# A change to a kernel

A Trainium2 kernel in raw Bass. Each change is traced through the code before it is run; then its result is given, and at the end why.

## The kernel

This version passes the check below. Parts that the changes do not touch are left out, as marked.

~~~python
import concourse.bass as bass
from concourse import mybir
from contextlib import ExitStack
P = 128
def bass_gnn_then_routed_ffn(
    nc: bass.Bass,
    x: bass.AP,
    src: bass.AP,
    dst: bass.AP,
    edge_weight: bass.AP,
    gnn_W1: bass.AP,
    gnn_b1: bass.AP,
# ... lines 13 to 21 left out
):
    f32, i32, i16 = mybir.dt.float32, mybir.dt.int32, mybir.dt.int16
    ALU, ACT, AX = mybir.AluOpType, mybir.ActivationFunctionType, mybir.AxisListType
    N, C = x.shape
    E = dst.shape[0]
    HID = ffn_W1.shape[1]
# ... lines 28 to 37 stand in the diff
    NH = NG // HALF
    NB = -(-N // P)
# ... lines 40 to 45 stand in the diff
    HA = (NB - LATE) // 2
    CLEAR = AGG * 17 // 32
    GCH = -(-NG // P)
    AHEAD = 4
    TBL = NG + AHEAD * HALF
    FULL_ROWS = E // GE
    LAST_EDGES = E - FULL_ROWS * GE
    FIRST_GATHERS = [max(1, -(-(E - (NG - 1 - u) * GE) // P)) if E < (NG - u) * GE else T for u in range(HALF)]
    FEWER = [T - n for n in FIRST_GATHERS] + [0] * HALF
    BODY = (GCH - 1) * P
    TAILG = NG - BODY
    NT = NB + NX - 1
    QB = 4
    RING = 2 * QB
    LB = 7
    PAY = HID + C
    FAR = float(NT * P)
    PG = P + NX
    PERB = 512 // PG
    FUSED = 2 * PERB
    EPS = 1e-5
    PACK = 14
    KWIN = (N - 1) // W
    LNT = 7
    LNR = LNT * P
# ... lines 71 to 81 stand in the diff
    pay_d = nc.dram_tensor("pay_scratch", [NPAD, PAY], f32, kind="Internal").ap()
    ctx = ExitStack()
    with ctx:
        def sb(name, shape, dt=f32):
            return ctx.enter_context(nc.sbuf_tensor(name, shape, dt))
        def ps(name, shape):
            return ctx.enter_context(nc.psum_tensor(name, shape, f32))
        def sem(name):
# ... lines 90 to 102 stand in the diff
        wg1 = sb("wg1", [P, KC, C])
        wg2 = sb("wg2", [P, KC, C])
        w1 = sb("w1", [P, KC, HID])
        identg = sb("identg", [P, KH, PG])
        b1col = sb("b1col", [P, KH])
        brow = sb("brow", [P, 2 * C + NX])
        zb = sb("zb", [P, C])
        ident = sb("ident", [P, P])
# ... lines 111 to 113 left out
        zeros = sb("zeros", [P, KC, P])
        stage = sb("stage", [P, KC, P])
# ... lines 116 to 118 left out
        HT = work[:, 0:HID].rearrange("p (k n) -> p k n", k=KH)
# ... lines 120 to 150 left out
        iota_p = sb("iota_p", [P, P])
        iota_w, tnum = iota_p[:, 0:W], iota_p[:, 0:NT]
# ... lines 153 to 163 left out
        def gvec(n, dt=f32):
            v = flat[:, 6 * RW + n * GCH:6 * RW + (n + 1) * GCH]
            return v if dt is f32 else v.bitcast(dt)
# ... lines 167 to 174 left out
        wdk = flat[:, 0:NX * KH * C].rearrange("p (k xc) -> p k xc", k=KH)
        o1 = NX * KH * C
        bd = flat[:, o1:o1 + NX * C]
        o2 = o1 + NX * C
# ... lines 179 to 181 left out
        lane_is = flat[:, o3:o3 + 2 * LB * P].rearrange("p (s b n) -> p s b n", s=2, b=LB)
        o4 = o3 + 2 * LB * P
        in_tile = work[:, 0:2 * LB * NT].rearrange("p (s b n) -> p s b n", s=2, b=LB)
        tile_is = flat[:, o4:o4 + 2 * LB * NT].rearrange("p (s b n) -> p s b n", s=2, b=LB)
        HTx = work[:, 0:2 * HID].rearrange("p (b k n) -> p b k n", b=2, k=KH)
        assert KC == 2 and max(o3 + QB * PAY, o4 + 2 * LB * NT) <= KC * AGG and 6 * RW + 8 * GCH <= KC * AGG
        assert 8 * GCH * P <= 16 * C and 7 * NB * NX + 16 * NB <= SLOTS * T * C
        pA = ps("pA", [P, 2, 512])
        pZ = ps("pZ", [P, 512])
# ... lines 191 to 205 stand in the diff
        s_const = sem("constants_ready")
        NCONST = 10 + sum(n > 0 for n in FEWER)
        s_rows_clear = sem("edge_rows_padded")
        s_rows = [sem(f"edge_rows_loaded_{n}") for n in ("src", "dst", "weight")]
        s_w = sem("weights_loaded")
        s_tchain = sem("dve_table_step")
        s_float = sem("edge_rows_float")
        s_rel = sem("edge_rows_relative")
        s_tT = sem("table_transposed")
        s_tcopied = sem("table_copied")
        s_gvec = sem("group_vectors_ready")
# ... lines 217 to 233 left out
        s_aggclear = sem("aggT_cleared")
        s_blkclear = sem("aggT_block_cleared")
        s_idx = [sem(f"indices_staged_{l}") for l in range(2)]
# ... lines 237 to 242 stand in the diff
        s_ovadd = [sem(f"overflow_added_{l}") for l in range(2)]
        s_ovc = [sem(f"overflow_window_moved_{l}") for l in range(2)]
        s_stage = [sem(f"block_staged_{l}") for l in range(2)]
# ... lines 246 to 298 left out
        def need(eng, semaphore, value):
            if isinstance(value, int) and value < 1:
                return
            eng.wait_ge(semaphore, value)
        def hold(eng, semaphore, value):
            if isinstance(value, int) and value < 1:
                return
            eng.wait_ge(semaphore, value)
            if not isinstance(value, int):
                eng.sem_inc(s_held[eng.engine], 1)
        class Steps:
            def __init__(self, eng, semaphore):
                self.eng, self.sem, self.base, self.n = eng, semaphore, 0, 0
            def then(self, ins, own=False):
                self.n += 1
                ins.then_inc(self.sem, 1)
                (hold if own else need)(self.eng, self.sem, self.base + self.n)
# ... lines 316 to 340 left out
        def _(sp):
            tables = ((rsrc_i, src, s_rows[0]), (rdst_i, dst, s_rows[1]), (rwgt, edge_weight, s_rows[2]))
            def body(to, frm, done):
                sp.dma_start(to[:, 0:GCH - 1, :],
                             frm[0:BODY * GE].rearrange("(c p e) -> p c e", p=P, e=GE)).then_inc(done, 16)
            def tail(to, frm, done):
                sp.dma_start(to[0:FULL_ROWS - BODY, GCH - 1, :],
                             frm[BODY * GE:FULL_ROWS * GE].rearrange("(p e) -> p e", e=GE)).then_inc(done, 16)
                sp.dma_start(to[FULL_ROWS - BODY:FULL_ROWS - BODY + 1, GCH - 1, 0:LAST_EDGES],
                             frm[FULL_ROWS * GE:E].rearrange("(a e) -> a e", a=1)).then_inc(done, 16)
# ... lines 351 to 357 left out
            for to, frm in ((wg1, gnn_W1), (wg2, gnn_W2), (w1, ffn_W1),
                            (identg[:, :, P:PG], ffn_Wg)):
                sp.dma_start(to[:, :, :], frm.rearrange("(k p) n -> p k n", p=P)).then_inc(s_w, 16)
# ... lines 361 to 369 left out
            with sp.Fori(0, NB) as b:
                sp.wait_ge(s_elu[0], b + 3)
                sp.dma_start(h1_d[block_of(b), :], hout).then_inc(s_h1st, 16)
# ... lines 373 to 407 left out
            sp.dma_start(bd, ffn_bd.rearrange("x (a c) -> a (x c)", a=1).to_broadcast([P, NX * C])).then_inc(s_wd, 16)
# ... lines 409 to 414 left out
        def _(pool):
            pool.memset(rdst_i[0:TAILG, GCH - 1, :], N - 1).then_inc(s_rows_clear, 1)
            pool.memset(rsrc_i[0:TAILG, GCH - 1, :], 0).then_inc(s_rows_clear, 1)
            pool.memset(rwgt[0:TAILG, GCH - 1, :], 0.0).then_inc(s_rows_clear, 1)
# ... lines 419 to 427 left out
            for t in (tdst, twgt, tsrc):
                pool.memset(t[:, :, NG:TBL], 0.0).then_inc(s_tbl_clear, 1)
# ... lines 430 to 434 left out
            for u in range(HALF):
                if FEWER[u]:
                    pool.memset(rows[:, u, FIRST_GATHERS[u]:T, :], 0.0).then_inc(s_const, 1)
            def gathers(layer, source, h, quarter, first=False):
                half = quarter % 2
                for u in range(HALF):
                    s = half * HALF + u
                    if u == 0:
                        hold(pool, s_idx[layer], h + 1)
                    hold(pool, s_mm[layer], HALF * h + u + 1)
                    for t in range(FIRST_GATHERS[u] if first else T):
                        at = idx[:, quarter, u, t:t + 1]
                        pool.indirect_dma_start(rows[:, s, t, :], None, source,
                                                bass.IndirectOffsetOnAxis(at, 0))\
                            .then_inc(s_gath[layer][s], 16)
            def halves(layer, source, low, high):
                for h in range(low, high):
                    gathers(layer, source, h, h % 4)
            def rounds(layer, source, low, high):
                with pool.Fori(low // 4, high // 4) as r:
# ... lines 455 to 473 stand in the diff
                hold(pool, s_ids, t + 1)
                pool.indirect_dma_start(payx[:, q, :], None, pay_d,
                                        bass.IndirectOffsetOnAxis(ids[:, r:r + 1], 0)).then_inc(s_pg[q], 16)
# ... lines 477 to 479 left out
            def scatter(t, q, r):
                hold(pool, s_o, t + 3)
# ... lines 482 to 499 left out
        def _(act):
            def copy_table(n):
                c = n % GCH
                cnt = P if c < GCH - 1 else TAILG
# ... lines 504 to 510 stand in the diff
               .then_inc(s_aggclear, 1)
            for n in range(3 * GCH):
                copy_table(n)
            act.wait_ge(s_const, NCONST)
            act.wait_ge(s_grow, 1)
# ... lines 516 to 521 stand in the diff
                act.activation(stage[:, :, :], aggT[:, :, block_of(j)],
                               ACT.Copy).then_inc(s_stage[layer], 1)
            def exponent(layer, j):
# ... lines 525 to 529 left out
            def tick1(j, h):
# ... lines 531 to 533 left out
                if flows(0, j):
                    hold(act, s_stage[0], j + 2)
                    act.activation(aggT[:, :, block_of(j)], zeros[:, :, :], ACT.Copy).then_inc(s_blkclear, 1)
            def tick2(j, h):
# ... lines 538 to 549 left out
                act.activation(payh[:, FUSED * P:], pT[:, C:C + (KH - FUSED) * P], ACT.Copy).then_inc(s_payc, 1)
# ... lines 551 to 556 left out
            def chunk_rows(c):
                at = c * LNR - ((c + 3) >> 4) * LNSHORT - ((c + 2) >> 4) * LNR
                return bass.ds(at if isinstance(c, int) else nc.s_assert_within(
                    at, 0, N - LNR, skip_runtime_bounds_check_because="the last chunk ends at the last row"), LNR)
            def load_chunk(c, buf):
                act.dma_start(xc[buf], x[chunk_rows(c), :].rearrange("(p t) f -> p t f", t=LNT)).then_inc(s_xin, 16)
            def row_root(pair, s):
                act.wait_ge(s_var, pair + 1)
                act.activation(std[:, s:s + 2, :], mv[:, s:s + 2, :, 1], ACT.Sqrt, bias=epsc[:, :]).then_inc(s_std, 1)
            def row_normalise(pair, s):
                act.wait_ge(s_nmr, pair + 1)
                for n in range(2):
                    for t in range(T):
                        last = act.activation(rows[:, s + n, t, :], rows[:, s + n, t, :], ACT.Identity,
                                              bias=nmr[:, s + n, t:t + 1], scale=rstd[:, s + n, t:t + 1])
                    last.then_inc(s_na, 1)
# ... lines 573 to 575 left out
            def chunk_normalise(c, buf):
                act.wait_ge(s_xnmr, c + 1)
                for t in range(LNT):
                    last = act.activation(xc[buf][:, t, :], xc[buf][:, t, :], ACT.Identity,
                                          bias=xnmr[:, t:t + 1], scale=xrstd[:, t:t + 1])
                last.then_inc(s_xna, 1)
            def chunk_store(c, buf):
                hold(act, s_xna, c + 1)
                act.dma_start(xn_d[chunk_rows(c), :].rearrange("(p t) f -> p t f", t=LNT), xc[buf])\
# ... lines 585 to 609 stand in the diff
            for half in range(2):
                raw_half(RAWI - 1, half, False)
            act.wait_ge(s_xin, 16 * (LNC + 1))
            act.preload_act_table(ACT.Exp)
            for layer in range(2):
# ... lines 615 to 620 stand in the diff
                ticks(act, start, end, lambda j: (tick1, tick2)[layer](j, NH))
                if layer == 0:
                    tick1(NB, None)
            act.wait_ge(s_dlog, 1)
            act.activation(gate(1)[:, LATE:, :], gate(0)[:, LATE:, :], ACT.Exp).then_inc(s_gexp, 1)
# ... lines 626 to 630 left out
            act.activation(gate(1)[:, 0:LATE, :], gate(0)[:, 0:LATE, :], ACT.Exp).then_inc(s_gexp, 1)
            NUM = per_node(12)
            for c in range(NB // LB):
# ... lines 634 to 641 left out
            act.activation(stage[0:NB, 0, :], pG, ACT.Copy).then_inc(s_gTc, 1)
            def copy_half(t, b2):
                act.wait_ge(s_eT, t + 1)
                act.wait_ge(s_y, t + 1)
                act.activation(HTx[:, b2, 0:KH // 2, :],
                               (pB, pC)[b2][:, 0:512].rearrange("p (k n) -> p k n", k=KH // 2),
                               ACT.Copy).then_inc(s_eTa, 1)
# ... lines 649 to 653 left out
        def _(dve):
# ... lines 655 to 657 left out
            v.memset(aggT[:, 1, 0:CLEAR], 0.0).then_inc(s_aggclear, 1)
            def stage_idx(layer, h, at):
                to = idx[:, bass.ds(at, 1), :, :].rearrange("p a g t -> p (a g) t")
                v.tensor_copy(to, tsrc[:, :, bass.ds(h * HALF, HALF)].rearrange("p t g -> p g t"))\
                 .then_inc(s_idx[layer], 1)
            def tables():
                parts = ((P, slice(0, GCH - 1)), (TAILG, slice(GCH - 1, GCH)))
                dve.wait_ge(s_rows[0], 3 * 16)
                for n, c in parts:
                    v.tensor_copy(rsrc[0:n, c, :], rsrc_i[0:n, c, :]).then_inc(s_float, 1)
                dve.wait_ge(s_rows[1], 3 * 16)
# ... lines 669 to 675 stand in the diff
                dve.wait_ge(s_tcopied, GCH)
                dve.wait_ge(s_tbl_clear, 3)
                for at in range(AHEAD):
                    stage_idx(0, at, at)
                for c in range(GCH):
                    n = P if c < GCH - 1 else TAILG
                    v.tensor_scalar(rrel[0:n, c, :], rdst[0:n, c, :], LO[0:n, c:c + 1], None, ALU.subtract)\
# ... lines 683 to 697 stand in the diff
            dve.wait_ge(s_grow, 1)
            LOr, HIr, NVf, INC, STA = grow(1, i32), grow(0), grow(2), grow(3), grow(4)
            tc.then(v.tensor_copy(LOr[:, 0:NG], pROW[0]))
            tc.then(v.tensor_copy(NVf[:, 0:NG], pROW[1]))
            tc.then(v.tensor_scalar(HIr[:, 0:NG], NVf[:, 0:NG], float(W), float(W - 1), ALU.mult, ALU.add))
            tc.then(v.tensor_tensor(HIr[:, 0:NG], HIr[:, 0:NG], pROW[0], ALU.add))
            tc.then(v.tensor_scalar(HIr[:, 0:NG], HIr[:, 0:NG], float(N - 1), None, ALU.min))
            tc.then(v.tensor_tensor_scan(INC[:, 0:NG], NVf[:, 0:NG], NVf[:, 0:NG], 0.0, ALU.add, ALU.bypass))
            tc.then(v.tensor_tensor(STA[:, 0:NG], INC[:, 0:NG], NVf[:, 0:NG], ALU.subtract))
# ... lines 707 to 713 stand in the diff
            A, B, R = grow(5), grow(6), grow(7, i32)
            FL = grow(2)
            FLX = (grow(1), grow(2))
            A1 = grow(7)
            tc.then(v.memset(work[0:1, 5 * GCH * P:7 * GCH * P], -float(P)))
            tc.then(v.tensor_reduce(A[:, 0:NH], HIr[:, 0:NG].rearrange("o (h g) -> o h g", g=HALF),
                                    axis=AX.X, op=ALU.max))
            d = 1
            while d <= NH:
                tc.then(v.tensor_tensor(B[:, 0:NH + 1], A[:, 0:NH + 1], A[:, d:d + NH + 1], ALU.max))
                A, B, d = B, A, 2 * d
            tc.then(v.tensor_copy(R[:, 0:NH], A[:, 1:NH + 1]))
            tc.then(v.tensor_scalar(R[:, 0:NH], R[:, 0:NH], 7, None, ALU.arith_shift_right))
# ... lines 727 to 735 stand in the diff
            tc.then(v.tensor_tensor(FL[:, 0:NH], INC4[:, :, HALF - 1], STA4[:, :, 0], ALU.subtract))
            tc.then(v.tensor_scalar(FL[:, 0:NH], FL[:, 0:NH], 1.0, 65536.0, ALU.min, ALU.mult))
            tc.then(v.memset(FL[:, NH:NH + 1], 0.0))
            tc.then(v.tensor_copy(FLX[0][:, 0:NH + 1], FL[:, 0:NH + 1]))
            for word, ends, to in ((0, A1, 3), (1, A, 0)):
                F = FLX[word]
                tc.then(v.tensor_tensor(F[:, 1:NH + 1], F[:, 1:NH + 1], ends[:, 0:NH], ALU.add))
                tc.then(v.scalar_tensor_tensor(out=F[:, 2:NH + 1], in0=ends[:, 0:NH - 1], scalar=256.0,
                                               in1=F[:, 2:NH + 1], op0=ALU.mult, op1=ALU.add))
                tc.then(v.tensor_copy(regs[0:1, :, to], F[:, 0:NH + 1]))
            tc.then(v.memset(work[:, LNT * C:2 * HID + C], 0.0))
            tc.then(v.memset(pZ[:, :], 0.0))
            tc.then(v.memset(pT[:, 0:C], 0.0))
            v.memset(bmv[:, :], 1.0).then_inc(s_regs, 1)
            for sm in (s_zb[0], s_zb[1], s_xn2, s_hb, s_elu[0], s_elu[1], s_var2, s_xTc, s_lg):
                dve.sem_inc(sm, 1)
            dve.sem_inc(s_o, 2)
            dve.wait_ge(s_const, NCONST)
            dve.wait_ge(s_tcopied, 3 * GCH)
# ... lines 755 to 766 stand in the diff
                    with dve.Fori(ws, we) as w:
                        k = within(w - ws + 1, 1, KWIN)
                        v.tensor_scalar(cur[:, :], tdst[:, :, bass.ds(g, 1)].rearrange("p t g -> p (t g)"),
                                        woff[:, bass.ds(k, 1)], None, ALU.subtract).then_inc(s_ovc[layer], 1)
                        dve.wait_ge(s_ovc[layer], w + 1)
                        for t in range(T):
                            last = v.tensor_scalar(Sov[:, t, :], iota_w[:, :], cur[:, t:t + 1],
                                                   twgt[:, t, bass.ds(g, 1)], ALU.is_equal, ALU.mult)
                        last.then_inc(s_ovS[layer], 1)
                        dve.wait_ge(s_ovmm[layer], w + 1)
                        at = within(base + k * W, 0, N - 1)
                        far = aggT[:, :, bass.ds(at, W)]
# ... lines 779 to 809 stand in the diff
                    for t in range(T):
                        last = v.bn_stats(stats[:, s + n, t, :], rows[:, s + n, t, :])
                last.then_inc(s_st, 1)
                hold(dve, s_st, pair + 1)
                for n in range(2):
                    for t in range(T):
                        last = v.bn_aggr(mv[:, s + n, t, :], stats[:, s + n, t, :])
                last.then_inc(s_var, 1)
            def row_scales(pair, s):
                dve.wait_ge(s_std, pair + 1)
                v.reciprocal(rstd[:, s:s + 2, :], std[:, s:s + 2, :]).then_inc(s_rstd, 1)
                dve.wait_ge(s_rstd, pair + 1)
                v.scalar_tensor_tensor(out=nmr[:, s:s + 2, :], in0=mv[:, s:s + 2, :, 0], scalar=-1.0,
                                       in1=rstd[:, s:s + 2, :], op0=ALU.mult, op1=ALU.mult).then_inc(s_nmr, 1)
            def chunk_statistics(c, buf):
                dve.wait_ge(s_xin, 16 * (c + 1))
                for t in range(LNT):
                    last = v.bn_stats(xstats[:, t, :], xc[buf][:, t, :])
                last.then_inc(s_xs, 1)
                hold(dve, s_xs, c + 1)
                for t in range(LNT):
                    last = v.bn_aggr(xmv[:, t, :], xstats[:, t, :])
                last.then_inc(s_xvar, 1)
            def chunk_scales(c):
# ... lines 834 to 836 left out
                v.scalar_tensor_tensor(out=xnmr[:, :], in0=xmv[:, :, 0], scalar=-1.0, in1=xrstd[:, :],
                                       op0=ALU.mult, op1=ALU.mult).then_inc(s_xnmr, 1)
# ... lines 839 to 857 left out
            def logits_before(j):
# ... lines 859 to 862 left out
                v.tensor_tensor(lgpart[:, 1, :], pLG, brow[:, 2 * C:2 * C + NX], ALU.add).then_inc(s_lgp, 1)
                dve.wait_ge(s_lgp, j + 1)
                v.tensor_tensor(LG[:, bass.ds(j * -1 + (NB + DEPTH), 1), :].rearrange("p b e -> p (b e)"), lgpart[:, 0, :],
                                lgpart[:, 1, :], ALU.add).then_inc(s_lg, 1)
            def tick2(j, between=None):
# ... lines 868 to 873 left out
                if flows(3, j):
                    dve.wait_ge(s_xT, j + 1)
                    dve.wait_ge(s_hT, j + 1)
                    v.tensor_copy(xnT, pT[:, 0:C].rearrange("p (k n) -> p k n", k=KC)).then_inc(s_xTc, 1)
                if flows(4, j):
                    dve.wait_ge(s_hT, j + 1)
                    dve.wait_ge(s_gelu, j + 1)
                    v.tensor_tensor(hid, pB[:, :].rearrange("p (k n) -> p k n", k=KH),
                                    b1col[:, :].unsqueeze(2).to_broadcast([P, KH, P]), ALU.add).then_inc(s_hb, 1)
                if flows(1, j):
                    bc.then(elu(1, j, zb[:, :]))
                if flows(2, j):
# ... lines 886 to 888 left out
                    v.tensor_scalar(xn2, x1, bmv[:, 0:1], bstd[:, 1:2], ALU.subtract, ALU.mult).then_inc(s_xn2, 1)
                if flows(1, j):
# ... lines 891 to 893 left out
                    v.tensor_tensor(x1, zb[:, :], xb, ALU.add).then_inc(s_elu[1], 1)
# ... lines 895 to 897 left out
            for layer in range(2):
                if layer:
                    dve.wait_ge(s_blkclear, NB)
                    dve.wait_ge(s_xin, 16 * (LNC + 1))
                    dve.wait_ge(s_w, 8 * 16)
                    for s in range(SLOTS):
# ... lines 904 to 918 stand in the diff
                        h = 2 * i + half
                        ahead, value = (1 - half) * HALF, (i + half + 1) * (16 * T)
# ... lines 921 to 938 stand in the diff
                with dve.Fori(0 if layer else RAWI, ITERS) as i:
                    for half in range(2):
                        h = 2 * i + half
# ... lines 942 to 953 stand in the diff
                if layer == 0:
                    tick1(NB)
# ... lines 956 to 958 left out
            PLi, TLi = (per_node(n).bitcast(i32) for n in (13, 14))
            EARLY, LAST_ONES, ALL = slice(LATE, NB), slice(0, LATE), slice(0, NB)
            def wide(a, b):
                return a[:, b].unsqueeze(2).to_broadcast([P, b.stop - b.start, NX])
            def across(a, b):
                return a.unsqueeze(1).to_broadcast([P, b.stop - b.start, NX])
# ... lines 965 to 975 left out
            def valid_choice(b):
                v.tensor_tensor(OHg[:, b, :], SCg[:, b, :], wide(VAL, b), ALU.mult).then_inc(s_oh, 1)
# ... lines 978 to 988 left out
            dve.wait_ge(s_mm[1], NG + SLOTS)
# ... lines 990 to 1050 left out
            for c in range(NB // LB):
# ... lines 1052 to 1056 left out
                v.tensor_tensor(in_tile[:, n, :, :], tnum[:, :].unsqueeze(1).to_broadcast([P, LB, NT]),
                                blocks(TIL, NT), ALU.is_equal).then_inc(s_in, 1)
                v.tensor_tensor(lane_is[:, n, :, :], iota_p[:, :].unsqueeze(1).to_broadcast([P, LB, P]),
                                blocks(LAN, P), ALU.is_equal).then_inc(s_lane, 1)
                if c == 1:
                    gate_sums(LAST_ONES)
                    v.tensor_tensor(GATEg, EMg, RSg, ALU.mult).then_inc(s_gfin, 1)
            dve.wait_ge(s_lmm, NB // LB)
            et = Steps(dve, s_et)
            et.then(v.tensor_scalar(lists[:, :], pL, float(N), None, ALU.add))
            def stage_ids(t, r):
                v.tensor_copy(ids[:, r:r + 1], lists[:, bass.ds(t, 1)]).then_inc(s_ids, 1)
# ... lines 1069 to 1076 left out
            v.tensor_scalar(etab[0:1, :], ex, float(C), None, ALU.mult).then_inc(s_etr, 1)
            dve.wait_ge(s_wd, 16 * (KH + 1))
            dve.wait_ge(s_etr, 1)
            def copy_half(t, b2):
                dve.wait_ge(s_eT, t + 1)
                v.tensor_copy(HTx[:, b2, KH // 2:KH, :],
                              (pB, pC)[b2][:, 512:1024].rearrange("p (k n) -> p k n", k=KH // 2)).then_inc(s_eTd, 1)
            def output(t, q, nth):
                ec = dve.value_load(etab[0:1, bass.ds(t, 1)], min_val=0, max_val=(NX - 1) * C)
                dve.wait_ge(s_y, t + 3)
                v.tensor_tensor(obuf[:, q, :], pA[:, q % 2, 0:C], bd[:, bass.ds(ec, C)], ALU.add).then_inc(s_yb, 1)
                dve.wait_ge(s_gg[q], 16 * nth)
                dve.wait_ge(s_yb, t + 1)
                v.scalar_tensor_tensor(out=obuf[:, q, :], in0=obuf[:, q, :], scalar=gates[:, q:q + 1],
                                       in1=payx[:, q, HID:PAY], op0=ALU.mult, op1=ALU.add).then_inc(s_o, 1)
# ... lines 1092 to 1103 left out
        def _(pe):
            mm = nc.tensor.matmul
            for layer in range(2):
                pe.sem_inc(s_mm[layer], SLOTS)
            pe.wait_ge(s_const, 4)
            def transposed(n, rowtable, c):
# ... lines 1110 to 1117 stand in the diff
            for c in range(GCH):
                transposed(c, rsrc, c)
            pe.wait_ge(s_rows[2], 3 * 16)
# ... lines 1121 to 1125 left out
            pe.wait_ge(s_gvec, 1)
            for c in range(GCH):
                cnt = P if c < GCH - 1 else TAILG
                at = NG - c * P - cnt
                for to, vector in zip(pROW, (gvec(0), gvec(3))):
                    last = mm(to[:, at:at + cnt], vector[0:cnt, c:c + 1], flip[0:cnt, P - cnt:P],
                              start=True, stop=True)
            last.then_inc(s_grow, 1)
            pe.wait_ge(s_tcopied, 3 * GCH)
            pe.wait_ge(s_regs, 1)
            pe.wait_ge(s_const, NCONST)
# ... lines 1137 to 1142 stand in the diff
                        last = mm(to[:, k * W:(k + 1) * W], rows[:, slot, t, k * P:(k + 1) * P], Sx[:, t, :],
                                  start=(t == 0), stop=(t == T - 1))
                last.then_inc(semaphore, 1)
            def z_part(layer, j):
# ... lines 1147 to 1149 left out
                for k in range(KC):
                    last = mm(pZ[:, 0:C], stage[:, k, :], wg[:, k, :], start=(k == 0), stop=(k == KC - 1))
# ... lines 1152 to 1154 left out
            def tick2(j):
# ... lines 1156 to 1163 left out
                for m in range(FUSED, KH):
                    at = C + (m - FUSED) * P
# ... lines 1166 to 1187 left out
            def rows_ready(layer, i, h, u, half, raw):
                if raw:
                    pe.wait_ge(s_na, HALF * h + u + 1)
                else:
                    pe.wait_ge(s_gath[layer][half * HALF + u], (i + 1) * (16 * T) - 16 * FEWER[half * HALF + u])
            def half_of(layer, i, half, raw, tick):
                h = 2 * i + half
                ovf, start, end = half_flags(pe, layer, h)
                with pe.If(ovf > 0):
                    for u in range(HALF):
                        ws, we = overflow_windows(pe, HALF * h + u)
                        with pe.If(ws < we):
                            with pe.Fori(ws, we) as w:
                                rows_ready(layer, i, h, u, half, raw)
                                pe.wait_ge(s_ovS[layer], w + 1)
                                products(half * HALF + u, Sov, pOV, s_ovmm[layer])
                            pe.wait_ge(s_ovadd[layer], we)
                for u in range(HALF):
# ... lines 1206 to 1216 stand in the diff
                    half_of(0, i, half, True, None)
            pe.wait_ge(s_na, HALF * (2 * RAWI + 1))
            for layer, tick in ((0, tick1), (1, tick2)):
                with pe.Fori(0 if layer else RAWI, ITERS) as i:
                    for half in range(2):
                        half_of(layer, i, half, False, tick)
                _, start, end = half_flags(pe, layer, NH)
                ticks(pe, start, end, tick)
            def early(what, n):
                b = slice(LATE + n * HA, LATE + (n + 1) * HA)
                return mm(pA[:, n, 0:HA * NX], what[:, :], gate(3)[:, b, :].rearrange("p b e -> p (b e)"),
                          start=True, stop=True)
            def late(to, what):
                return mm(to[:, 0:LATE * NX], what[:, :], gate(3)[:, 0:LATE, :].rearrange("p b e -> p (b e)"),
# ... lines 1231 to 1246 left out
            late(pC, ones).then_inc(s_rank, 1)
# ... lines 1248 to 1259 left out
            nc.tensor.transpose(pG, per_node(4), ident[:, :]).then_inc(s_gT, 1)
            pe.wait_ge(s_wd, 16 * (KH + 1))
# ... lines 1262 to 1301 left out
~~~

## The check

Each version is built for the chip and then run in the instruction-level simulator with its race detector on. The run must end, and the outputs must be finite and agree with the reference within bounds. A version can fail by a data race, a semaphore race, a deadlock, NaN or inf, wrong values, a read of memory that it has not written, or a refusal by the build. The simulator fills memory that was never written with NaN and refuses most reads of bytes that still belong to an earlier tile.

## Change 1, to the kernel above

~~~diff
--- before.py
+++ after.py
@@ -28,10 +28,10 @@
     NX = ffn_Wg.shape[1]
     KC = C // P
     KH = HID // P
-    T = 4
+    T = 7
     GE = T * P
-    W = 96
-    SLOTS = 8
+    W = P
+    SLOTS = 4
     HALF = SLOTS // 2
     ITERS = -(-E // (GE * SLOTS))
     NG = ITERS * SLOTS
@@ -40,6 +40,7 @@
     LAST = N - (NB - 1) * P
     NPAD = NB * P
     LEAD = 3
+    PACE = 0.875
     DEPTH = 5
     AGG = NPAD + W
     LATE = DEPTH + 1
@@ -71,11 +72,11 @@
     LNC = NB // LNT
     RAWI = LNC // 2 + 1
     LNSHORT = LNC * LNR - N
-    assert NH - 1 + LEAD >= NB and LATE + 2 * HA == NB
-    assert SLOTS == 2 * HALF and HALF == 4 and NB < 256 and NPAD < (1 << PACK)
-    assert NB % (2 * LB) == 0 and C + (KH - FUSED) * P <= 512 and 0 < TAILG <= 32 and FULL_ROWS > BODY
+    assert int(PACE * (NH - 1)) + LEAD >= NB and NH <= P and LATE + 2 * HA == NB
+    assert SLOTS == 2 * HALF and HALF == 2 and T * P <= 1024 and NB < 256 and NPAD < (1 << PACK)
+    assert NB % (2 * LB) == 0 and C + (KH - FUSED) * P <= 512 and 0 < TAILG <= P and FULL_ROWS > BODY
     assert NB == LNC * LNT and LNC == 2 * (RAWI - 1) and RAWI % 2 == 0 and LNC == 14 and NT % RING == 1 and NH < P
-    assert ITERS % 2 == 1 and ITERS > RAWI + 2 and RAWI % 4 == 0 and E > (NG - SLOTS) * GE
+    assert NH % 4 == 0 and ITERS > RAWI + 3 and RAWI % 4 == 0 and E > (NG - SLOTS) * GE
     xn_d = nc.dram_tensor("xn_scratch", [N, C], f32, kind="Internal").ap()
     h1_d = nc.dram_tensor("h1_scratch", [NPAD, C], f32, kind="Internal").ap()
     gate_d = nc.dram_tensor("gate_scratch", [NB, P], f32, kind="Internal").ap()
@@ -90,13 +91,15 @@
             return ctx.enter_context(nc.semaphore(name))
         aggT = sb("aggT", [P, KC, AGG])
         rows = sb("rows", [P, SLOTS, T, C])
-        tdst = sb("tdst", [P, T, TBL])
-        twgt = sb("twgt", [P, T, TBL])
+        tab = sb("tab", [P, 2, T, TBL])
+        tdst, twgt = tab[:, 0, :, :], tab[:, 1, :, :]
+        tnext = sb("tnext", [P, 2, 2, T, HALF])
         tsrc = sb("tsrc", [P, T, TBL], i16)
         idx = sb("idx", [P, AHEAD, HALF, T], i32)
         S = sb("S", [P, HALF, T, W])
         Sov = sb("Sov", [P, T, W])
         cur = sb("cur", [P, T])
+        gsum = sb("gsum", [P, HALF * C])
         woff = sb("woff", [P, KWIN + 1])
         regs = sb("regs", [1, NH + 1, 4], i32)
         wins = sb("wins", [1, NG, 2], i32)
@@ -191,15 +194,15 @@
         pT = ps("pT", [P, 512])
         pB = ps("pB", [P, 1024])
         pC = ps("pC", [P, 1024])
-        pOV = pZ[:, C:C + KC * W]
-        pROW = (pC[0:1, 0:NG], pT[0:1, 0:NG])
+        pOV = pA[:, 1, 0:KC * W]
+        pROW = (pA[0:1, 0, 0:NG], pT[0:1, 0:NG])
         pL = pT[:, 0:NT]
         pG = pZ[0:NB, 0:P]
         pF = pC[:, :].rearrange("p (b n) -> p b n", b=2)[:, :, 0:PERB * PG].rearrange("p b (c g) -> p b c g", g=PG)
-        pLG = pZ[:, C + KC * W:C + KC * W + NX]
-        def group_sum(u):
-            at = u % 2 * C
-            return pA[:, u // 2, at:at + KC * W]
+        pLG = pZ[:, C:C + NX]
+        pG2 = pA[:, 0, :]
+        pSUM = pA[:, 1, :]
+        assert HALF * C <= 512 and KC * W == C and 2 * C <= 512
         block = ctx.enter_context(nc.Block())
         s_held = {e.engine: sem(f"held_{n}") for n, e in
                   (("sync", nc.sync), ("pool", nc.gpsimd), ("dve", nc.vector), ("act", nc.scalar))}
@@ -237,6 +240,9 @@
         s_gath = [[sem(f"rows_gathered_{l}_{i}") for i in range(SLOTS)] for l in range(2)]
         s_S = [sem(f"S_ready_{l}") for l in range(2)]
         s_mm = [sem(f"group_multiplied_{l}") for l in range(2)]
+        s_gc = [sem(f"group_sums_copied_{l}") for l in range(2)]
+        s_tr = [sem(f"group_sums_transposed_{l}") for l in range(2)]
+        s_tab = [sem(f"table_columns_copied_{l}") for l in range(2)]
         s_add = [sem(f"group_added_{l}") for l in range(2)]
         s_ovS = [sem(f"overflow_S_ready_{l}") for l in range(2)]
         s_ovmm = [sem(f"overflow_multiplied_{l}") for l in range(2)]
@@ -455,19 +461,19 @@
                     for n in range(4):
                         gathers(layer, source, 4 * r + (low % 4 + n), (low + n) % 4)
             RAWH = 2 * RAWI + 1
-            LOOPS = (RAWH - 2) // 4 * 4 + 2
+            LOOPS = RAWH // 4 * 4
             pool.wait_ge(s_tcopied, 3 * GCH)
             gathers(0, x, 0, 0, first=True)
-            halves(0, x, 1, 2)
-            rounds(0, x, 2, LOOPS)
+            halves(0, x, 1, 4)
+            rounds(0, x, 4, LOOPS)
             halves(0, x, LOOPS, RAWH)
             pool.wait_ge(s_xst, 16 * LNC + 1)
-            halves(0, xn_d, RAWH, RAWH + 1)
-            rounds(0, xn_d, RAWH + 1, NH)
+            halves(0, xn_d, RAWH, LOOPS + 4)
+            rounds(0, xn_d, LOOPS + 4, NH)
             pool.wait_ge(s_h1st, 16 * NB)
             gathers(1, h1_d, 0, 0, first=True)
-            halves(1, h1_d, 1, 2)
-            rounds(1, h1_d, 2, NH)
+            halves(1, h1_d, 1, 4)
+            rounds(1, h1_d, 4, NH)
             pool.wait_ge(s_payst, 16 * NB)
             pool.wait_ge(s_x1st, 16 * NB)
             def gather(t, q, r):
@@ -504,7 +510,7 @@
                 act.wait_ge(s_tT, n + 1)
                 at = NG - c * P - cnt
                 act.activation((tsrc, twgt, tdst)[n // GCH][:, :, at:at + cnt],
-                               pB[:, (n % 2) * 512:(n % 2 + 1) * 512].rearrange("p (t g) -> p t g", t=T)[:, :, 0:cnt],
+                               (pB, pC)[n % 2][:, 0:T * P].rearrange("p (t g) -> p t g", t=T)[:, :, 0:cnt],
                                ACT.Copy).then_inc(s_tcopied, 1)
             act.wait_ge(s_const, 2)
             act.activation(aggT[:, 1, CLEAR:], zeros[:, 0, 0:1].to_broadcast([P, AGG - CLEAR]), ACT.Copy)\
@@ -516,6 +522,9 @@
             act.wait_ge(s_tcopied, 3 * GCH)
             act.activation(aggT[:, 0, :], zeros[:, 0, 0:1].to_broadcast([P, AGG]), ACT.Copy).then_inc(s_aggclear, 1)
             act.wait_ge(s_regs, 1)
+            def copy_sums(layer, h):
+                act.wait_ge(s_mm[layer], HALF * h + HALF + SLOTS)
+                act.activation(gsum[:, :], pG2, ACT.Copy).then_inc(s_gc[layer], 1)
             def stage_block(layer, j, h):
                 act.wait_ge(s_add[layer], HALF * h + HALF)
                 hold(act, s_z[layer], j + 1)
@@ -585,25 +594,22 @@
                    .then_inc(s_xst, 16)
             load_chunk(0, 0)
             act.sem_inc(s_xst, 1)
-            for pair in range(HALF // 2):
-                row_root(pair, 2 * pair)
+            row_root(0, 0)
             row_normalise(0, 0)
             chunk_root(0)
-            row_normalise(1, 2)
             def raw_half(i, half, with_chunk):
                 h = 2 * i + half
                 ahead = (1 - half) * HALF
                 if with_chunk:
                     hold(act, s_xst, 16 * h + 1)
                     load_chunk(h + 1, 1 - half)
-                row_root(2 * h + 2, ahead)
-                row_normalise(2 * h + 2, ahead)
+                row_root(h + 1, ahead)
+                row_normalise(h + 1, ahead)
+                copy_sums(0, h)
                 if with_chunk:
                     chunk_normalise(h, half)
                     chunk_store(h, half)
                     chunk_root(h + 1)
-                row_root(2 * h + 3, ahead + 2)
-                row_normalise(2 * h + 3, ahead + 2)
             with act.Fori(0, LNC // 2) as i:
                 for half in range(2):
                     raw_half(i, half, True)
@@ -615,6 +621,7 @@
                 with act.Fori(0 if layer else RAWI, ITERS) as i:
                     for half in range(2):
                         h = 2 * i + half
+                        copy_sums(layer, h)
                         _, start, end = half_flags(act, layer, h)
                         ticks(act, start, end, lambda j: (tick1, tick2)[layer](j, h))
                 _, start, end = half_flags(act, layer, NH)
@@ -669,7 +676,7 @@
                 for n, c in parts:
                     tc.then(v.tensor_copy(rdst[0:n, c, :], rdst_i[0:n, c, :]))
                 LO, HI, D, Q = gvec(0), gvec(1), gvec(2), gvec(3)
-                Di, Qi, NVi = gvec(5, i32), gvec(6, i32), gvec(7, i32)
+                Di, Qi = gvec(5, i32), gvec(6, i32)
                 tc.then(v.memset(flat[:, 6 * RW:6 * RW + 2 * GCH], 0.0))
                 for n, c in parts:
                     tc.then(v.tensor_reduce(LO[0:n, c], rdst[0:n, c, :], axis=AX.X, op=ALU.min))
@@ -683,15 +690,11 @@
                      .then_inc(s_rel, 1)
                 for n, c in parts:
                     tc.then(v.tensor_reduce(HI[0:n, c], rdst[0:n, c, :], axis=AX.X, op=ALU.max))
-                assert W == 96
+                assert W == 128
                 tc.then(v.tensor_tensor(D, HI, LO, ALU.subtract))
                 tc.then(v.tensor_copy(Di, D))
-                tc.then(v.tensor_scalar(Qi, Di, 5, None, ALU.arith_shift_right))
-                tc.then(v.tensor_copy(Q, Qi))
-                tc.then(v.tensor_scalar(D, Q, 21846.0, None, ALU.mult))
-                tc.then(v.tensor_copy(Di, D))
-                tc.then(v.tensor_scalar(NVi, Di, 16, None, ALU.arith_shift_right))
-                v.tensor_copy(Q, NVi).then_inc(s_gvec, 1)
+                tc.then(v.tensor_scalar(Qi, Di, 7, None, ALU.arith_shift_right))
+                v.tensor_copy(Q, Qi).then_inc(s_gvec, 1)
             tables()
             dve.wait_ge(s_const, 4)
             v.tensor_copy(identg[:, :, 0:P], ident[:, :].unsqueeze(1).to_broadcast([P, KH, P])).then_inc(s_const, 1)
@@ -707,7 +710,7 @@
             for r, frm in ((0, STA), (1, INC)):
                 tc.then(v.tensor_copy(wins[0:1, :, r], frm[:, 0:NG]))
             LO4 = LOr[:, 0:NG].rearrange("o (h g) -> o h g", g=HALF)
-            for r in range(2):
+            for r in range(HALF // 2):
                 pair = regs[0:1, 0:NH, 1 + r]
                 tc.then(v.tensor_scalar(pair, LO4[:, :, 2 * r + 1], PACK, None, ALU.logical_shift_left))
                 tc.then(v.tensor_tensor(pair, pair, LO4[:, :, 2 * r], ALU.bitwise_or))
@@ -727,9 +730,11 @@
             tc.then(v.tensor_copy(A[:, 0:NH], R[:, 0:NH]))
             tc.then(v.tensor_scalar(A[:, 0:NH], A[:, 0:NH], -1.0, float(NB - 1), ALU.mult, ALU.add))
             dve.wait_ge(s_const, NCONST)
-            tc.then(v.tensor_scalar(B[:, 0:NH], tnum[0:1, 0:NH], float(LEAD), None, ALU.add))
+            tc.then(v.tensor_scalar(B[:, 0:NH], iota_p[0:1, 0:NH], PACE, float(LEAD), ALU.mult, ALU.add))
+            tc.then(v.tensor_copy(R[:, 0:NH], B[:, 0:NH]))
+            tc.then(v.tensor_copy(B[:, 0:NH], R[:, 0:NH]))
             tc.then(v.tensor_tensor(A[:, 0:NH], A[:, 0:NH], B[:, 0:NH], ALU.min))
-            tc.then(v.tensor_scalar(A1[:, 0:NH], tnum[0:1, 0:NH], 2.0, -4.0 * (RAWI - 1), ALU.mult, ALU.add))
+            tc.then(v.tensor_scalar(A1[:, 0:NH], iota_p[0:1, 0:NH], 2.0, -4.0 * (RAWI - 1), ALU.mult, ALU.add))
             tc.then(v.scalar_tensor_tensor(out=A1[:, 0:NH], in0=A1[:, 0:NH], scalar=0.0, in1=A[:, 0:NH],
                                            op0=ALU.max, op1=ALU.min))
             INC4, STA4 = (a[:, 0:NG].rearrange("o (h g) -> o h g", g=HALF) for a in (INC, STA))
@@ -755,12 +760,16 @@
             dve.wait_ge(s_tbl_clear, 3)
             dve.wait_ge(s_regs, 1)
             dve.wait_ge(s_aggclear, 3)
-            def build_S(layer, g, half):
-                dve.wait_ge(s_mm[layer], g + (SLOTS - HALF + 1))
-                for t in range(T):
-                    last = v.tensor_scalar(S[:, half, t, :], iota_w[:, :], tdst[:, t, bass.ds(g, 1)],
-                                           twgt[:, t, bass.ds(g, 1)], ALU.is_equal, ALU.mult)
-                last.then_inc(s_S[layer], 1)
+            def copy_columns(layer, h, buf):
+                v.tensor_copy(tnext[:, buf, :, :, :], tab[:, :, :, bass.ds(h * HALF, HALF)]).then_inc(s_tab[layer], 1)
+            def build_S(layer, h, buf):
+                dve.wait_ge(s_tab[layer], h + 1)
+                for u in range(HALF):
+                    dve.wait_ge(s_mm[layer], HALF * h + u + (SLOTS - HALF + 1))
+                    for t in range(T):
+                        last = v.tensor_scalar(S[:, u, t, :], iota_w[:, :], tnext[:, buf, 0, t, u:u + 1],
+                                               tnext[:, buf, 1, t, u:u + 1], ALU.is_equal, ALU.mult)
+                    last.then_inc(s_S[layer], 1)
             def overflow(layer, g, base):
                 ws, we = overflow_windows(dve, g)
                 with dve.If(ws < we):
@@ -779,31 +788,25 @@
                         v.tensor_tensor(far, far, pOV.rearrange("p (k n) -> p k n", k=KC), ALU.add)\
                          .then_inc(s_ovadd[layer], 1)
                         hold(dve, s_ovadd[layer], w + 1)
-            def bases_of(h, u):
-                pair = dve.value_load(regs[0:1, bass.ds(h, 1), 1 + u // 2], min_val=0,
+            def bases_of(h):
+                pair = dve.value_load(regs[0:1, bass.ds(h, 1), 1], min_val=0,
                                       max_val=(1 << 2 * PACK) - 1)
                 return [nc.s_assert_within(one, 0, N - 1, skip_runtime_bounds_check_because=
                                            "a dst is below the number of nodes")
                         for one in (pair & ((1 << PACK) - 1), pair >> PACK)]
             def wide_groups(layer, h):
                 hold(dve, s_add[layer], HALF * h + HALF)
-                for u in range(0, HALF, 2):
-                    bases = bases_of(h, u)
-                    for n in range(2):
-                        overflow(layer, HALF * h + u + n, bases[n])
-            def pair_ready(layer, h, u):
-                bases = bases_of(h, u)
-                dve.wait_ge(s_mm[layer], HALF * h + u + 2 + SLOTS)
-                return bases
-            def add_group(layer, h, u, base):
-                g = HALF * h + u
-                hold(dve, s_add[layer], g + HALF)
-                to = aggT[:, :, bass.ds(base, W)]
-                v.tensor_tensor(to, to, group_sum(u).rearrange("p (k n) -> p k n", k=KC), ALU.add)\
-                 .then_inc(s_add[layer], 1)
-            def next_matrices(layer, h, u):
-                for n in range(2):
-                    build_S(layer, HALF * h + HALF + u + n, u + n)
+                bases = bases_of(h)
+                for u in range(HALF):
+                    overflow(layer, HALF * h + u, bases[u])
+            def add_groups(layer, h):
+                bases = bases_of(h)
+                dve.wait_ge(s_tr[layer], h + 1)
+                for u in range(HALF):
+                    hold(dve, s_add[layer], HALF * h + u + HALF)
+                    to = aggT[:, :, bass.ds(bases[u], W)]
+                    v.tensor_tensor(to, to, pSUM[:, u * C:(u + 1) * C].rearrange("p (k n) -> p k n", k=KC), ALU.add)\
+                     .then_inc(s_add[layer], 1)
             def row_statistics(pair, s, value):
                 for n in range(2):
                     dve.wait_ge(s_gath[0][s + n], value - 16 * FEWER[s + n])
@@ -904,15 +907,15 @@
                         dve.wait_ge(s_gath[0][s], 16 * (T * ITERS - FEWER[s]))
                     for at in range(AHEAD):
                         stage_idx(layer, at, at)
+                    tc.then(v.memset(pB[:, T * P:1024], 0.0))
                     tc.then(v.memset(pC[:, :], 0.0))
                 dve.sem_inc(s_add[layer], HALF)
-                for u in range(HALF):
-                    build_S(layer, u, u)
+                for buf in range(2):
+                    copy_columns(layer, buf, buf)
+                build_S(layer, 0, 0)
                 if layer == 0:
-                    for pair in range(HALF // 2):
-                        row_statistics(pair, 2 * pair, 16 * T)
-                    for pair in range(HALF // 2):
-                        row_scales(pair, 2 * pair)
+                    row_statistics(0, 0, 16 * T)
+                    row_scales(0, 0)
                     chunk_statistics(0, 0)
                     chunk_scales(0)
                     def raw_half(i, half, with_chunk):
@@ -921,18 +924,15 @@
                         ovf, _, _ = half_flags(dve, 0, h)
                         with dve.If(ovf > 0):
                             wide_groups(0, h)
-                        for u in range(0, HALF, 2):
-                            pair = 2 * h + 2 + u // 2
-                            row_statistics(pair, ahead + u, value)
-                            bases = pair_ready(0, h, u)
-                            add_group(0, h, u, bases[0])
-                            row_scales(pair, ahead + u)
-                            add_group(0, h, u + 1, bases[1])
-                            next_matrices(0, h, u)
-                            if with_chunk and u == 0:
-                                chunk_statistics(h + 1, 1 - half)
+                        row_statistics(h + 1, ahead, value)
+                        row_scales(h + 1, ahead)
+                        build_S(0, h + 1, 1 - half)
+                        if with_chunk:
+                            chunk_statistics(h + 1, 1 - half)
+                        add_groups(0, h)
                         if with_chunk:
                             chunk_scales(h + 1)
+                        copy_columns(0, h + 2, half)
                         stage_idx(0, h + AHEAD, (i & 1) * 2 + half)
                     for h in range(2 * RAWI):
                         raw_half(h // 2, h % 2, h < LNC)
@@ -942,12 +942,10 @@
                         ovf, start, end = half_flags(dve, layer, h)
                         with dve.If(ovf > 0):
                             wide_groups(layer, h)
+                        build_S(layer, h + 1, 1 - half)
                         ticks(dve, start, end, (tick1, tick2)[layer])
-                        for u in range(0, HALF, 2):
-                            bases = pair_ready(layer, h, u)
-                            for n in range(2):
-                                add_group(layer, h, u + n, bases[n])
-                            next_matrices(layer, h, u)
+                        add_groups(layer, h)
+                        copy_columns(layer, h + 2, half)
                         stage_idx(layer, h + AHEAD, (i & 1) * 2 + half)
                 _, start, end = half_flags(dve, layer, NH)
                 ticks(dve, start, end, (tick1, tick2)[layer])
@@ -1110,8 +1108,7 @@
                 cnt = P if c < GCH - 1 else TAILG
                 need(pe, s_tcopied, n - 1)
                 for t in range(T):
-                    at = (n % 2) * 512 + t * P
-                    last = nc.tensor.transpose(pB[:, at:at + cnt], rowtable[0:cnt, c, t * P:(t + 1) * P],
+                    last = nc.tensor.transpose((pB, pC)[n % 2][:, t * P:t * P + cnt], rowtable[0:cnt, c, t * P:(t + 1) * P],
                                                flip[0:cnt, P - cnt:P])
                 last.then_inc(s_tT, 1)
             pe.wait_ge(s_float, 2)
@@ -1137,6 +1134,19 @@
             for sm in (s_xT, s_hT, s_z[0], s_z[1], s_log, s_hback):
                 pe.sem_inc(sm, 1)
             pe.sem_inc(s_y, 2)
+            def group_products(slot, u):
+                for t in range(T):
+                    last = mm(pG2[:, u * C:(u + 1) * C], S[:, u, t, :], rows[:, slot, t, :],
+                              start=(t == 0), stop=(t == T - 1))
+                return last
+            def transpose_sums(layer, h):
+                pe.wait_ge(s_gc[layer], h + 1)
+                pe.wait_ge(s_add[layer], HALF * h + HALF)
+                for u in range(HALF):
+                    for k in range(KC):
+                        at = u * C + k * P
+                        last = nc.tensor.transpose(pSUM[:, at:at + P], gsum[:, at:at + P], ident[:, :])
+                last.then_inc(s_tr[layer], 1)
             def products(slot, Sx, to, semaphore):
                 for k in range(KC):
                     for t in range(T):
@@ -1206,11 +1216,10 @@
                     g = HALF * h + u
                     rows_ready(layer, i, h, u, half, raw)
                     pe.wait_ge(s_S[layer], g + 1)
-                    if u % 2 == 0:
-                        pe.wait_ge(s_add[layer], g + 2)
-                    products(half * HALF + u, S[:, u, :, :], group_sum(u), s_mm[layer])
+                    group_products(half * HALF + u, u).then_inc(s_mm[layer], 1)
                 if not raw:
                     ticks(pe, start, end, tick)
+                transpose_sums(layer, h)
             pe.wait_ge(s_w, 8 * 16)
             with pe.Fori(0, RAWI) as i:
                 for half in range(2):
~~~

### Trace

1. Hunks in order.
 - Constants: T 4→7, W 96→128, SLOTS 8→4 (HALF 2), PACE added, asserts changed.
 - SBUF: `tab` holds tdst and twgt; `tnext` and `gsum` are new.
 - PSUM: pOV to pA bank 1, pROW[0] to pA bank 0, pLG to pZ[:, C:C+NX]; pG2 is pA bank 0, pSUM is pA bank 1.
 - Semaphores s_gc, s_tr, s_tab, two each.
 - Pool: loop splits by 4.
 - ACT: table copies alternate pB/pC; `copy_sums`; raw halves use one pair.
 - DVE: window count by shift 7, one base word, pace ramp, `copy_columns`, `build_S` per half, `add_groups`, pB memset.
 - PE: transposes alternate pB/pC; `group_products`, `transpose_sums`.

2. Sizes. `LNC == 14` and LNT=7 give NB=98. `NT % RING == 1` with NT=97+NX fits NX=8, and the code implies C=256. E is not printed. The old asserts (ITERS odd, NH-1+3>=98, TAILG<=32) confine old NG to a narrow range: ITERS=49, NG=392, TAILG=8 fits, so E is near 200000. Taking that: GE=896, ITERS=56, NG=224, NH=112, GCH=2, TAILG=96, FULL_ROWS=223, LAST_EDGES=192, TBL=232, RAWI=8. Asserts: int(0.875·111)+3=100>=98, NH%4=0, 200000>220·896=197120. The unchanged `7 * NB * NX + 16 * NB <= SLOTS * T * C` reads 7056<=7168. All hold.

3. Space. rows shrinks by 4096 B per partition and wins by 1344. Growth: S 1024, Sov 2048, gsum 2048, aggT 256, regs and tnext 224 each; tab and tsrc about level. Net is a few hundred bytes; the total rests on unprinted lines. PSUM stays at 2+1+1+2+2=8 banks. Semaphores: s_gath loses 8, and 6 are added.

4. Table load. Is a transpose across a bank possible? Columns are t·128..+128 and 512 is a multiple of 128, so no. `need(pe, s_tcopied, n - 1)`: n=2 waits for copy 0 of pB. n=0 has cnt=128, so pB columns 0..895 are wholly written; `v.memset(pB[:, T * P:1024], 0.0)` covers the rest before tick2 reads `pB[:, :]`, and pC is cleared whole. The DVE had waited `s_tcopied` 3·GCH, so ACT's reads are finished.

5. pROW in pA bank 0: PE writes before s_grow, DVE reads after it, and PE's next pA write follows `pe.wait_ge(s_regs, 1)`. Ordered.

6. Window count and ramp. D>>7 is the number of further 128-wide windows. Is R=grow(7) clobbered by A1=grow(7)? R is read back into B before A1 is written, each behind tc.then. The doubling scan reaches d=64, reading to 64+113=177 of 256. iota_p has 128 columns for NH=112, where tnum could have been too short. ends[14]=2·14-28=0, so half 15, the last raw one, has no tick; ends[111]=min(98,100)=98 completes the blocks. `regs` column 1 carries both bases, and column 2 loses its reader.

7. build_S. Initially s_tab=2 and S(0) waits for 1. At h=0, S(1) needs s_tab 2, and s_mm 2+u+3: the initial 4 plus groups 0..u. `copy_columns(0, 2, 0)` then makes s_tab 3, which half 1 needs. Last, h=111: S(112) reads columns 224..225; copy 113 reads 226..227, below TBL. Does copy_columns(h+2, half) overwrite columns S(h) still reads? S(h) finished before PE's products(h), and the copy follows `dve.wait_ge(s_tr[layer], h + 1)`, which follows them. At the layer change the unread S(112) is followed by tc.then memsets on the same DVE queue, strict FIFO in the Trainium skill on ScalarE and VectorE queues; their waits lie before the new copy.

8. PE sums. S[:,u,t,:] as stationary gives [node, channel] in pG2. The u=1 start clears bank bits only after u=0 is complete; the Trainium skill on PSUM says first_mm clears bits, not data, so u=0's sum survives. ACT waits s_mm=2h+2+4, which is the end of u=1. PE's next pG2 write follows `pe.wait_ge(s_gc[layer], h + 1)`. Is gsum overwritten during transposes? copy_sums(h+1) waits for products(h+1), issued after transposes(h); the Trainium skill on TensorE says matmuls complete in program order. Closed. Four 128-column transposes fill pSUM as (u, k, node), the order `add_groups` rearranges.

9. Bank 1 shared by pOV and pSUM. Transposes(h) wait s_add>=2h+2, so adds of h-1 are finished. Overflow products(h) wait s_ovS, which DVE raises after `hold(dve, s_add[layer], HALF * h + HALF)`. PE waits `s_ovadd >= we` before going on, so DVE's far reads are over before transposes write. While DVE reads pSUM, PE may write pG2, another bank. No collision found.

10. Deadlock. Half h: DVE overflow, S(h+1) after products(h); PE products, ticks, transposes; ACT copy_sums, ticks; DVE ticks, adds. stage_block waits s_add 2h+2, met by half h-1. Adds wait s_tr, which needs ticks and copy_sums, neither of which needs adds(h). Raw halves: ACT row_root(h+1) follows DVE row_statistics(h+1); row_normalise follows row_scales; copy_sums precedes chunk_normalise, chunk_store and chunk_root; chunk_scales(h+1) waits chunk_root(h+1), after ACT's copy. No cycle.

11. Gathers. RAWH=17, LOOPS=16: 0; 1..3; 4..15; 16; then xn_d 17..19; 20..111. Each half once, quarter h%4. hold s_mm 2h+u+1 equals completion of the group at h-2. FIRST_GATHERS[0]=ceil(192/128)=2; tail rows[:,0,2:7] are zeroed and counted in NCONST. stage_idx at 115 reads columns 230..231, inside 232.

12. aggT. base+W<=12499+128=12627 below AGG 12672. HI includes the full window, so a tick's blocks are not touched by later adds. The second add holds for the first, which covers overlapping windows.

13. Forecast: no fault is found in the printed lines. The riskiest new access is pSUM sharing a bank with pOV, closed by `pe.wait_ge(s_add[layer], HALF * h + HALF)` and the s_ovadd wait. The left-out lines that use W, T or TAILG and the SBUF total remain the residual risk. A pass is expected.

Verdict before the run: it passes the check (chance of passing: 80 in 100).

### Result

The version passed the check. It also gave the right result on a Trainium2 chip.

## Why change 1 passed

A near version failed with a data race:

~~~text
PsumBankConflict: PSUM bank conflict (core 0): DVE WRITE(pB) and the earlier Activation READ(pB) both use PSUM bank 5, partitions 0-31, and nothing orders them: the earlier instruction is Activation instruction #6 and engine DVE is only synchronized with Activation instructions through #5.
Prior Instruction I-1802 : ACT Activation wait:S[table_transposed]>=5 out=[dt.float32@tab_set+96:[[3248, 128], [232, 7], [1, 128]]] in=[dt.float32@pB_set:[[1024, 128], [1, 896]], 0, 1, 0] func=ActivationFunctionType.Copy  update:S[table_copied]++1
[cut]
~~~

From that version to this one:

~~~diff
--- before.py
+++ after.py
@@ -195,13 +195,13 @@
         pB = ps("pB", [P, 1024])
         pC = ps("pC", [P, 1024])
-        pOV = pZ[:, C:C + KC * W]
+        pOV = pA[:, 1, 0:KC * W]
         pROW = (pA[0:1, 0, 0:NG], pT[0:1, 0:NG])
         pL = pT[:, 0:NT]
         pG = pZ[0:NB, 0:P]
         pF = pC[:, :].rearrange("p (b n) -> p b n", b=2)[:, :, 0:PERB * PG].rearrange("p b (c g) -> p b c g", g=PG)
-        pLG = pC[:, 512 - NX:512]
+        pLG = pZ[:, C:C + NX]
         pG2 = pA[:, 0, :]
         pSUM = pA[:, 1, :]
-        assert PERB * PG + NX <= 512 and HALF * C <= 512 and KC * W == C and 2 * C <= 512
+        assert HALF * C <= 512 and KC * W == C and 2 * C <= 512
         block = ctx.enter_context(nc.Block())
         s_held = {e.engine: sem(f"held_{n}") for n, e in
@@ -752,5 +752,4 @@
             tc.then(v.memset(pZ[:, :], 0.0))
             tc.then(v.memset(pT[:, 0:C], 0.0))
-            tc.then(v.memset(pB[:, T * P:1024], 0.0))
             v.memset(bmv[:, :], 1.0).then_inc(s_regs, 1)
             for sm in (s_zb[0], s_zb[1], s_xn2, s_hb, s_elu[0], s_elu[1], s_var2, s_xTc, s_lg):
@@ -909,4 +908,5 @@
                     for at in range(AHEAD):
                         stage_idx(layer, at, at)
+                    tc.then(v.memset(pB[:, T * P:1024], 0.0))
                     tc.then(v.memset(pC[:, :], 0.0))
                 dve.sem_inc(s_add[layer], HALF)
~~~

The place where this could most easily break is the clearing of pB's last columns. `copy_table` reads `(pB, pC)[n % 2][:, 0:T * P]`, 896 columns, so its columns 512 to 895 lie in pB's second bank. The memset writes columns 896 to 1023, the same bank though no shared byte.

The near version issued `v.memset(pB[:, T * P:1024], 0.0)` just before `s_regs`, ahead of `dve.wait_ge(s_tcopied, 3 * GCH)`. The message names the pair: that DVE write and I-1802. Its offset 96 is `NG - c * P - cnt` = 224-128, and `table_transposed`>=5 makes it n=4, the last pB copy. DVE was ordered only through Activation instruction #5. That fits `need(pe, s_tcopied, n - 1)`: for n=5 PE waits for four copies, n=0 to 3, so `s_grow` likely carries no order on n=4.

Here the memset stands under `if layer:`, after the 3·GCH wait, which covers every copy. No printed layer-0 line uses pB after the tables.

The rule comes from the message and the Trainium skill on PSUM: two engines on one bank and quadrant must be ordered, whatever the addresses. The moves of pOV and pLG are not in the message.

The trace in hindsight. The forecast was right. Step 4 decided it: "The DVE had waited `s_tcopied` 3·GCH, so ACT's reads are finished" is the order the near version lacked, though the step did not say that the two ranges share a bank. Step 13 ranked pSUM with pOV as riskiest; that order also holds. Step 2 guessed E and NX, while C=256 does follow from `KC == 2` and `KC * W == C`. Steps 6, 7 and 11 use the guessed shapes, and step 12 took N=12500, which is not printed, though its bound holds for any N up to NB·P=12544; the message confirms only NG=224, T=7 and TBL=232. Step 3's SBUF total rested on unprinted lines; the passing build settles it, and the passing run settles the left-out uses of W, T and TAILG for this check.

To carry over. When a PSUM clear is moved or added, compare banks rather than columns, and find the wait that covers the other engine's last access to that bank, not merely its second-last.
